# A change to a kernel

A Trainium2 kernel in Tile. Each change is traced through the code before it is run; then its result is given, and at the end why.

## The inputs

From the reference program:

~~~python
kernel_name = 'mk_sandwich_d1_jaxref_r4_da72ca'
_drawn_inputs = setup_inputs
def setup_inputs(seed: int=0):
    np.random.seed(seed)
    _w = jnp.asarray
    def _L0_attn_setup():
        import jax, jax.numpy as jnp
        import numpy as np
        DIM = 256
        DIM_HEAD = 64
        HEADS = DIM // DIM_HEAD
        B, N = (2, 512)
        LN_EPS = 1e-05
        RMS_EPS = 1e-08
        def _rmsnorm(x, gamma):
            d = x.shape[-1]
            norm = jnp.linalg.norm(x, axis=-1, keepdims=True) * d ** (-0.5)
            return x / jnp.maximum(norm, RMS_EPS) * gamma
        def _layernorm(x, gamma, beta):
            mu = jnp.mean(x, axis=-1, keepdims=True)
            var = jnp.var(x, axis=-1, keepdims=True)
            return (x - mu) * jax.lax.rsqrt(var + LN_EPS) * gamma + beta
        key = jax.random.key(seed)
        ks = jax.random.split(key, 8)
        s = DIM ** (-0.5)
        return {'x': jax.random.normal(ks[0], (B, N, DIM), dtype=jnp.float32), 'ln_gamma': jnp.ones((DIM,), jnp.float32), 'ln_beta': jnp.zeros((DIM,), jnp.float32), 'q_gamma': jnp.ones((DIM_HEAD,), jnp.float32), 'k_gamma': jnp.ones((DIM_HEAD,), jnp.float32), 'w_q': jax.random.normal(ks[1], (DIM, DIM), jnp.float32) * s, 'w_k': jax.random.normal(ks[2], (DIM, DIM), jnp.float32) * s, 'w_v': jax.random.normal(ks[3], (DIM, DIM), jnp.float32) * s, 'w_o': jax.random.normal(ks[4], (DIM, DIM), jnp.float32) * s, 'b_o': jnp.zeros((DIM,), jnp.float32)}
    _L0_attn_in = _L0_attn_setup()
    def _L0_ffn_setup():
        import jax, jax.numpy as jnp
        import numpy as np
        B, S, H, E = (2, 2048, 256, 8)
        SCALE = 0.5
        key = jax.random.key(seed)
        k1, k2 = jax.random.split(key)
        x = jax.random.normal(k1, (B, S, H), dtype=jnp.float32)
        gate_w = jax.random.normal(k2, (E, H), dtype=jnp.float32) * 0.02
        coeff = SCALE * (1.0 + 0.05 * jnp.arange(E, dtype=jnp.float32))
        expert_w = coeff[:, None, None] * jnp.eye(H, dtype=jnp.float32)
        return {'x': x, 'gate_w': gate_w, 'expert_w': expert_w}
    _L0_ffn_in = _L0_ffn_setup()
    _d = {'L0_attn_x': _L0_attn_in['x'], 'L0_attn_ln_gamma': _L0_attn_in['ln_gamma'], 'L0_attn_ln_beta': _L0_attn_in['ln_beta'], 'L0_attn_q_gamma': _L0_attn_in['q_gamma'], 'L0_attn_k_gamma': _L0_attn_in['k_gamma'], 'L0_attn_w_q': _L0_attn_in['w_q'], 'L0_attn_w_k': _L0_attn_in['w_k'], 'L0_attn_w_v': _L0_attn_in['w_v'], 'L0_attn_w_o': _L0_attn_in['w_o'], 'L0_attn_b_o': _L0_attn_in['b_o'], 'L0_ffn_gate_w': _L0_ffn_in['gate_w'], 'L0_ffn_expert_w': _L0_ffn_in['expert_w']}
    _x0 = _d['L0_attn_x']
    _d['L0_attn_x'] = jax.random.normal(jax.random.fold_in(jax.random.key(seed), 1), (2, 2048, 256), dtype=_x0.dtype)
    del _x0
    return _d
def setup_inputs(seed=0):
    import zlib
    import numpy as np
    out = dict(_drawn_inputs(seed))
    spreads = {'L0_attn_ln_gamma': (1.0, 0.2),
     'L0_attn_ln_beta': (0.0, 0.1),
     'L0_attn_q_gamma': (1.0, 0.2),
     'L0_attn_k_gamma': (1.0, 0.2),
     'L0_attn_b_o': (0.0, 0.1)}
    factors = {}
    for name, (base, spread) in spreads.items():
        noise = np.random.default_rng([zlib.crc32(name.encode()), seed]).standard_normal(out[name].shape)
        drawn = base * np.exp(spread * noise) if base else spread * noise
        out[name] = jnp.asarray(drawn.astype(out[name].dtype))
    for name, factor in factors.items():
        out[name] = (out[name] * factor).astype(out[name].dtype)
    return out
~~~

## The kernel

This version passes the check below. Parts that the changes do not touch are left out, as marked.

~~~python
# ... lines 1 to 4 stand in the diff
from concourse.masks import make_identity, make_upper_triangular
from concourse._compat import with_exitstack
F32 = mybir.dt.float32
I32 = mybir.dt.int32
U32 = mybir.dt.uint32
AF = mybir.ActivationFunctionType
ALU = mybir.AluOpType
AX = mybir.AxisListType
# ... lines 13 to 32 left out
):
    nc = tc.nc
    P = 128
    B, N, D = x.shape
    E = gate_w.shape[0]
    DH = q_gamma.shape[0]
    H = D // DH
    NCH = D // P
    NT = N // P
    NTT = B * NT
    KB = 512
    NKB = N // KB
    QT4 = KB // P
    XG = 4
    HP = P // DH
    const = ctx.enter_context(tc.tile_pool(name="const", bufs=1))
# ... lines 49 to 52 left out
    def load_x(g, pool, tag="xg", bufs=2):
# ... lines 54 to 77 left out
    early = ctx.enter_context(ExitStack())
    raw = early.enter_context(tc.tile_pool(name="raw_w", bufs=2))
# ... lines 80 to 97 left out
    bo = const.tile([P, D], F32, tag="bo", name="bo")
# ... lines 99 to 110 left out
    nc.scalar.activation(bound, gmx2, AF.Sqrt, scale=float(DH))
# ... lines 112 to 117 left out
    def turn_weight(w, pt, dst):
# ... lines 119 to 123 left out
        nc.vector.tensor_copy(dst, pt.rearrange("p (i o) c -> p i (o c)", i=NCH))
    psum_w = early.enter_context(
        tc.tile_pool(name="psum_w", bufs=2, space=bass.MemoryType.PSUM)
    )
    for i, (w, name) in enumerate(((wq_raw, "pt_wq"), (wk_raw, "pt_wk"))):
        pt = psum_w.tile([P, KB // P, P], F32, tag="ps_w", name=name)
        turn_weight(w, pt, wqkT[:, :, i, :])
    early.close()
# ... lines 132 to 137 left out
    def choose(small, pg, t, pick=None):
# ... lines 139 to 144 left out
        if pick is None:
# ... lines 146 to 148 left out
    def bounded_path():
        psum = path.enter_context(
            tc.tile_pool(name="psum_b", bufs=1, space=bass.MemoryType.PSUM)
# ... lines 152 to 155 left out
        small = path.enter_context(tc.tile_pool(name="small_b", bufs=8))
        kv = path.enter_context(tc.tile_pool(name="kv", bufs=2))
        path.enter_context(
            tc.manual_schedule(
                engines={
                    mybir.EngineType.PE,
                    mybir.EngineType.DVE,
# ... lines 163 to 167 left out
        wk = path.enter_context(tc.tile_pool(name="wk", bufs=2))
        route = path.enter_context(tc.tile_pool(name="route", bufs=1))
        dram = path.enter_context(
            tc.tile_pool(name="dram", bufs=1, space=bass.MemoryType.DRAM)
# ... lines 172 to 174 left out
        before = route.tile([P, P], F32, tag="before", name="before")
# ... lines 176 to 181 left out
        def turn_values():
            turn_weight(wv_raw, four(ps_m("pt_wv")), wvT)
            yield
        def turn_rest():
            nc.gpsimd.tensor_scalar(g_q8, g_q, DH**-0.5, None, ALU.mult)
            yield
            turn_weight(wo_raw, four(ps_m("pt_wo")), woT)
            turn_gate(four(ps_m("pt_gate")))
            yield
        def tables():
            make_upper_triangular(nc, before, 1.0, diag=False)
            nc.gpsimd.memset(allones, 1.0)
            for r, step, per_partition in ((col, 1, 0), (col128, P, 0), (token, P, 1)):
                nc.gpsimd.iota(
                    r,
                    [[step, r.shape[-1]]],
                    base=0,
                    channel_multiplier=per_partition,
                    allow_small_or_imprecise_dtypes=True,
                )
            yield
        def ps_m(name):
# ... lines 204 to 209 stand in the diff
            nc.vector.tensor_scalar(t[:, :n], src, scale, shift, ALU.mult, op)
            nc.gpsimd.tensor_tensor(dst, t[:, :n], mhalf[:, :n], ALU.pow)
        def moments(src, name):
            st = small.tile([P, nc.vector.BN_STATS_DIM], F32, tag="st", name=f"st_{name}")
# ... lines 214 to 218 left out
        def norm(src, name, shift=None):
            mv, rs = moments(src, name)
            if shift is None:
                shift = small.tile([P, 1], F32, tag="shift", name=f"shift_{name}")
            if attending:
# ... lines 224 to 231 stand in the diff
        def norm_on_act(dst, src, name):
            a = small.tile([P, 4], F32, tag="onact", name=f"onact_{name}")
            total, less, square, sd = (a[:, i : i + 1] for i in range(4))
            nc.scalar.activation(dst, src, AF.Copy, accum_out=total)
            nc.scalar.activation(less, total, AF.Copy, scale=-1.0 / D)
# ... lines 237 to 244 stand in the diff
        class Batch:
            def __init__(self, b):
                self.b = b
                self.QT = [None] * NKB
# ... lines 249 to 251 left out
        def project(bt, t):
            n = f"{bt.b}_{t}"
            src = x_tile(bt.b * NT + t)
            mv, rs = moments(src, f"a{n}")
            rsqrt(rs, mv[:, 1:2], 1.0 + LN_EPS, LN_EPS * LN_EPS, ALU.add)
            yield
            xn = wk.tile([P, D], F32, tag="xn", name=f"xn_{n}")
            nc.vector.tensor_scalar(xn, src, mv[:, 0:1], rs, ALU.subtract, ALU.mult)
            yield
            pt = ps_m(f"pt_x{n}")
# ... lines 262 to 265 left out
            xnT = wk.tile([P, NCH, P], F32, tag="xnT", name=f"xnT_{n}")
            for c in range(NCH):
                nc.scalar.activation(
                    xnT[:, c, :],
                    pt[:, c * P : (c + 1) * P],
                    AF.Identity,
                    bias=b_ln[:, c : c + 1],
                    scale=g_ln[:, c : c + 1],
                )
            yield
            pqk = ps_m(f"pqk{n}")
# ... lines 277 to 284 left out
            pv = ps_m(f"pv{n}")
# ... lines 286 to 293 left out
            qk = wk.tile([P, 2 * D], F32, tag="qk", name=f"qk_{n}", bufs=4)
            nc.scalar.copy(qk, pqk)
            nc.scalar.copy(bt.V[:, t, :], pv[:, :D])
            sq = wk.tile([P, 2 * D], F32, tag="sq", name=f"sq_{n}", bufs=1)
            nc.scalar.activation(sq, qk, AF.Square)
            yield
            ss = small.tile([P, 2 * H], F32, tag="ss", name=f"ss_{n}")
            nc.vector.tensor_reduce(
                ss, sq.rearrange("p (g d) -> p g d", d=DH), AX.X, ALU.add
# ... lines 303 to 305 left out
            yield
# ... lines 307 to 310 left out
            yield
            pt = ps_m(f"pt_qk{n}")
# ... lines 313 to 317 left out
            qb, j = divmod(t, QT4)
            if bt.QT[qb] is None:
                bt.QT[qb] = kv.tile([P, NCH, KB], F32, tag="QT", name=f"QT{n}", bufs=NKB + 1)
            pt3 = pt.rearrange("p (c n) -> p c n", n=P)
            qt = bt.QT[qb][:, :, bass.ts(j, P)]
            nc.scalar.activation(
                bt.KT[:, :, cols], pt3[:, NCH : 2 * NCH, :], AF.Copy, scale=g_k
# ... lines 325 to 327 left out
            else:
                nc.scalar.activation(qt, pt3[:, :NCH, :], AF.Copy, scale=g_q8)
            bt.done.add(t)
            yield
        def expert_weights(e):
            w = load_raw(raw, expert_w[e], f"we_raw{e}")
            yield
            yield
            wt = raw.tile([P, NCH, D], F32, tag="wraw", name=f"weT{e}")
            turn_weight(w, four(ps_m(f"pt_we{e}")), wt)
            for c in range(NCH):
                own = wt[:, c, c * P : (c + 1) * P]
                nc.vector.tensor_tensor(own, own, ident, ALU.add)
            nc.sync.dma_start(out=weTd[e], in_=wt)
            yield
        weD = None
        ring = []
        rows = []
        def more_room():
            for i in range(2):
                acc = wk.tile([P, HP, KB], F32, tag="acc", name=f"rows{i}", bufs=2)
                rows.extend(acc[:, r, i : i + D] for r in range(HP) for i in range(0, KB, D))
            KT = batches[-1].KT
            ring.extend(
# ... lines 352 to 355 left out
        def load_experts():
            nonlocal weD
            v = kv.tile([P, NT, D], F32, tag="V", name="ring")
            ring.extend(v[:, i : i + NCH, :] for i in range(0, NT, NCH))
            xg = wk.tile([P, 6, D], F32, tag="rows", name="rows", bufs=1)
            rows.extend(xg[:, i, :] for i in range(6))
            weD = kv.tile([P, NCH, E, D], F32, tag="KT", name="weD")
            for e in range(E):
                nc.sync.dma_start(out=weD[:, :, e, :], in_=weTd[e])
            yield
# ... lines 366 to 371 stand in the diff
                self.exp = route.tile([P, self.S], I32, tag=f"exp{name}", name=f"exp{name}")
                self.away = route.tile([P, n], F32, tag=f"away{name}", name=f"away{name}")
                rows = dict(x2=n * P, x2n=n * P, fn=self.S * P)
                for k, v in rows.items():
                    setattr(self, k, dram.tile([v, D], F32, tag=k + name, name=k + name))
        def order(gr):
            T, S, n = gr.T, gr.S, gr.name
            ps = ps_m(f"rank{n}")
# ... lines 380 to 382 left out
            rank = ps[:, : T * E].rearrange("p (t e) -> p t e", e=E)
            count = ps[:, P : P + T * E].rearrange("p (t e) -> p t e", e=E)
            def te(name):
                return wk.tile([P, NT, E], F32, tag="te", name=f"{name}{n}", bufs=3)[:, :T, :]
            upto = te("count")
            nc.vector.tensor_copy(upto, count)
            k = 1
            while k < T:
                more = te(f"upto{k}_")
                nc.vector.tensor_copy(more[:, :k, :], upto[:, :k, :])
                nc.vector.tensor_tensor(
                    more[:, k:, :], upto[:, k:, :], upto[:, : T - k, :], ALU.add
# ... lines 395 to 397 left out
            over = wk.tile([P, E, NT], F32, tag="over", name=f"over{n}", bufs=1)[:, :, :T]
# ... lines 399 to 404 left out
            tiles = small.tile([P, E], F32, tag="tiles", name=f"tiles{n}")
            nc.vector.tensor_reduce(tiles, over, AX.X, ALU.add)
            end = tiles
            k = 1
            while k < E:
                more = small.tile([P, E], F32, tag="tiles", name=f"end{k}_{n}")
                nc.vector.tensor_copy(more[:, :k], end[:, :k])
                nc.vector.tensor_tensor(more[:, k:], end[:, k:], end[:, : E - k], ALU.add)
                end = more
                k *= 2
            start = small.tile([P, E], F32, tag="start", name=f"start{n}")
            nc.vector.tensor_tensor(start, end, tiles, ALU.subtract)
            w = te("w")
            nc.vector.tensor_tensor(w, upto, count, ALU.subtract)
            nc.vector.tensor_tensor(w, w, rank, ALU.add)
            nc.vector.scalar_tensor_tensor(
                w, start.unsqueeze(1).to_broadcast([P, T, E]), float(P), w, ALU.mult, ALU.add
# ... lines 422 to 424 left out
            nc.vector.tensor_reduce(pos, w, AX.X, ALU.add)
            nc.vector.tensor_copy(gr.pos, pos)
            yield
            sl = wk.tile([P, NT + E, E - 1], F32, tag="over", name=f"sl{n}", bufs=1)[:, :S, :]
            nc.vector.tensor_tensor(
                sl,
                end[:, : E - 1].unsqueeze(1).to_broadcast([P, S, E - 1]),
                col[:, :S].unsqueeze(2).to_broadcast([P, S, E - 1]),
                ALU.is_le,
            )
            exp = small.tile([P, NT + E], F32, tag="exp", name=f"expf{n}", bufs=1)[:, :S]
            nc.vector.tensor_reduce(exp, sl, AX.X, ALU.add)
            nc.vector.tensor_copy(gr.exp, exp)
            ge = wk.tile([P, NT, NT + E], F32, tag="ge", name=f"ge{n}", bufs=1)[:, :T, : S + 1]
            nc.vector.tensor_tensor(
                ge,
                pos.unsqueeze(2).to_broadcast([P, T, S + 1]),
                col128[:, : S + 1].unsqueeze(1).to_broadcast([P, T, S + 1]),
# ... lines 443 to 445 left out
            nc.vector.tensor_reduce(tile_1, ge, AX.X, ALU.add)
            row = small.tile([P, NT], F32, tag="row", name=f"row{n}", bufs=1)[:, :T]
            nc.vector.tensor_scalar(row, tile_1, -float(P), float(P), ALU.mult, ALU.add)
            nc.vector.tensor_tensor(row, row, pos, ALU.add)
            ids = wk.tile([P, NT, NT + E], F32, tag="ids", name=f"ids{n}", bufs=1)[:, :T, :S]
            nc.vector.tensor_tensor(ids, ge[:, :, :S], ge[:, :, 1:], ALU.subtract)
            nc.vector.tensor_tensor(
                ids, ids, token[:, :T].unsqueeze(2).to_broadcast([P, T, S]), ALU.mult
            )
            inrow = []
            for t in range(0, T, QT4):
                eq = wk.tile([P, 2 * D], F32, tag="qk", name=f"inrow{n}_{t}", bufs=4)
                inrow.append(eq.rearrange("p (t d) -> p t d", d=P))
                nc.vector.tensor_tensor(
                    inrow[-1],
                    row[:, t : t + QT4].unsqueeze(2).to_broadcast([P, QT4, P]),
                    col.unsqueeze(1).to_broadcast([P, QT4, P]),
                    ALU.is_equal,
                )
            yield
            yield
            ps = ps_m(f"src{n}")
            for t in range(T):
                nc.tensor.matmul(
                    ps[:, :S],
                    inrow[t // QT4][:, t % QT4, :],
                    ids[:, t, :],
                    start=(t == 0),
                    stop=(t == T - 1),
                )
            nc.vector.tensor_copy(gr.src, ps[:, :S])
# ... lines 477 to 486 stand in the diff
            n = f"{gr.name}{j}"
            assert ring and rows, "a tile of places with no room"
            w, xg = ring.pop(0), rows.pop(0)
            nc.gpsimd.indirect_dma_start(
                out=xg,
                out_offset=None,
                in_=gr.x2n[:, :],
# ... lines 494 to 499 left out
                engines=[mybir.EngineType.SP],
                min_val=0,
                max_val=E - 1,
            )
# ... lines 504 to 541 stand in the diff
            if attending:
                z = wk.tile([P, 2 * D], F32, tag="fg", name=f"fg{n}")
            else:
                if not free:
                    qt = kv.tile([P, NCH, KB], F32, tag="QT", name=f"fg{n}", bufs=NKB + 1)
                    free.extend(qt[:, c, :] for c in range(NCH))
                z = free.pop(0)
            o, x2 = z[:, :D], z[:, D:]
            nc.gpsimd.indirect_dma_start(
                out=o,
                out_offset=None,
                in_=gr.fn[:, :],
                in_offset=bass.IndirectOffsetOnAxis(ap=gr.pos[:, t : t + 1], axis=0),
                bounds_check=gr.S * P - 1,
# ... lines 556 to 569 stand in the diff
            for c, r, oT, rt in ends:
                rows = slice(r * DH, (r + 1) * DH)
                nc.tensor.matmul(
                    pys[:, r, c * D : (c + 1) * D],
                    oT[rows, bass.ts(j, P)],
                    woT[rows, c, :],
# ... lines 576 to 581 stand in the diff
                nc.vector.scalar_tensor_tensor(
                    z,
                    pys[:, r, c * D : (c + 1) * D],
                    rt[:, r * QT4 + j : r * QT4 + j + 1],
                    y,
                    ALU.mult,
                    ALU.add,
                )
                y = z
# ... lines 591 to 614 stand in the diff
                kept = wk.tile([P, HP, KB], F32, tag="p", name=f"kept{tt}", bufs=5)
                x2n, last = kept[:, 0, :D], kept[:, 0, D:]
            nc.scalar.activation(x2n, x2, AF.Identity, bias=shift, scale=scale)
            if gr:
# ... lines 619 to 636 stand in the diff
                    pg[:, :E],
                    xT[:, c, :],
                    gateT[:, c, :],
# ... lines 640 to 647 stand in the diff
                    queue.append((now, order(gr)))
                    queue.sort(key=lambda q: q[0])
                return
            f = None
            EB = KB // D
# ... lines 653 to 659 stand in the diff
                            nc.tensor.matmul(
                                pes[:, r].rearrange("p e d -> p (e d)"),
                                xT[:, c, :],
                                weD[:, c, e + r * EB : e + (r + 1) * EB, :].rearrange(
                                    "p e d -> p (e d)"
                                ),
# ... lines 666 to 671 stand in the diff
                pe = pes[:, e // EB % HP, e % EB, :]
                if f is None:
                    nc.vector.tensor_scalar(z, pe, pick[:, e : e + 1], None, ALU.mult)
                else:
                    nc.vector.scalar_tensor_tensor(
# ... lines 677 to 702 stand in the diff
            begun.update((g, now) for g in new)
# ... lines 704 to 711 stand in the diff
        steps = [
            (b, qb, c, kc)
            for b in range(B)
            for qb in range(NKB)
# ... lines 716 to 719 left out
        for name, first, n in (("A", 0, NT), ("B", NT, NT - QT4)):
            groups.append(Group(name, n))
            groups[-1].first = first
        queue.append((NT + NT * NKB + 4, load_experts()))
        queue.append((2, turn_values()))
        queue.append((3, turn_rest()))
        queue.append((NT + 4, tables()))
        PAIR = 2
        def fetch(g):
            load_x(g, None)
            yield
        def projected(t):
            return NT + 4 + 3 * t
        for t in range(NT):
            queue.append((projected(t), project(batches[1], t)))
        for g in range(2, NTT // XG):
            last = (g - 1) * XG - 1
            queue.append((last + 1 if last < NT else projected(last - NT) + 1, fetch(g)))
        for e in range(E):
            queue.append((NT + 2 * e, expert_weights(e)))
        queue.sort(key=lambda q: q[0])
        def ready(i):
            b, qb, c, kc = steps[i]
            return batches[b].done.issuperset({kc, *range(qb * QT4, (qb + 1) * QT4)})
        def scores(i):
            b, qb, c, kc = steps[i]
            bt = batches[b]
            s = ps_s(f"s{i}")
            for r in range(HP):
                rows = slice(r * DH, (r + 1) * DH)
                nc.tensor.matmul(
                    s[:, r, :],
                    bt.KT[rows, c, bass.ts(kc, P)],
                    bt.QT[qb][rows, c, :],
                    start=True,
                    stop=True,
                )
            p = wk.tile([P, HP, KB], F32, tag="p", name=f"p{i}", bufs=5)
            nc.scalar.activation(p, s, AF.Exp, bias=nbound)
            return p
        def block_sums(i, acc, rt):
            sm = ps_m(f"sm{i}")
            for r in range(HP):
                for j in range(QT4):
                    nc.tensor.matmul(
                        sm[:, r * QT4 + j : r * QT4 + j + 1],
                        acc[:, r, bass.ts(j, P)],
                        ones,
# ... lines 768 to 775 stand in the diff
            if kc == 0:
                first = p
            elif kc == 1:
                acc = wk.tile([P, HP, KB], F32, tag="acc", name=f"acc{i}", bufs=2)
                nc.vector.tensor_tensor(acc, first, p, ALU.add)
            else:
                nc.vector.tensor_tensor(acc, acc, p, ALU.add)
        def weigh(i, p):
            nonlocal po
            b, qb, c, kc = steps[i]
            if kc == 0:
                po = psum.tile([P, KB], F32, tag="ps_o", name=f"po{i}", bufs=1)
            for r in range(HP):
                h = c * HP + r
                nc.tensor.matmul(
                    po[r * DH : (r + 1) * DH, :],
                    batches[b].V[:, kc, h * DH : (h + 1) * DH],
                    p[:, r, :],
# ... lines 794 to 799 stand in the diff
        now = lead = 0
        while not all(ready(i) for i in range(PAIR)):
            between(now)
            now += 1
# ... lines 804 to 815 stand in the diff
            now += 1
            for i, p in zip(mine, held):
                weigh(i, p)
            held = ahead
            b, qb, c, kc = steps[mine[-1]]
            if kc == NT - 1:
# ... lines 822 to 850 stand in the diff
        )
        raw = path.enter_context(tc.tile_pool(name="raw_g", bufs=2))
        small = path.enter_context(tc.tile_pool(name="small_g", bufs=4))
        gst = path.enter_context(tc.tile_pool(name="gst", bufs=1))
# ... lines 855 to 858 left out
        def ps_s(name):
            return psum.tile([P, KB], F32, tag="ps_s", name=name, bufs=5)
        def ps_t(name):
            return psum.tile([P, KB // P, P], F32, tag="ps_t", name=name, bufs=2)
# ... lines 863 to 867 left out
        def norm_scalars(src, name):
# ... lines 869 to 873 left out
            nc.scalar.activation(sd, mv[:, 1:2], AF.Sqrt, bias=eps)
# ... lines 875 to 877 left out
        def layernorm(dst, src, name):
            mean, rs = norm_scalars(src, name)
            nc.vector.tensor_scalar(dst, src, mean, rs, ALU.subtract, ALU.mult)
        ys = [gst.tile([P, D], F32, tag=f"y{t}", name=f"y{t}") for t in range(NTT)]
        with ExitStack() as attn_ctx:
            kv = attn_ctx.enter_context(tc.tile_pool(name="kv", bufs=1))
            wk = attn_ctx.enter_context(tc.tile_pool(name="wk", bufs=2))
            def project(b):
                QT = kv.tile([P, NCH, N], F32, tag="QT", name=f"QT{b}")
# ... lines 887 to 889 left out
                def norms(t):
                    n = f"{b}_{t}"
                    x1 = wk.tile([P, D], F32, tag="x1", name=f"x1_{n}")
                    layernorm(x1, x_tile(b * NT + t), f"a{n}")
                    xn = wk.tile([P, D], F32, tag="xn", name=f"xn_{n}")
                    layernorm(xn, x1, f"b{n}")
                    xns[t] = xn
                def products(t):
                    n = f"{b}_{t}"
                    xn = xns.pop(t)
# ... lines 900 to 902 left out
                    xnT = wk.tile([P, NCH, P], F32, tag="xnT", name=f"xnT_{n}")
                    for c in range(NCH):
                        nc.scalar.activation(
                            xnT[:, c, :],
                            pt[:, c, :],
                            AF.Identity,
                            bias=b_ln[:, c : c + 1],
                            scale=g_ln[:, c : c + 1],
# ... lines 911 to 930 left out
                    sq = wk.tile([P, 2 * D], F32, tag="sq", name=f"sq_{n}", bufs=1)
                    nc.scalar.activation(sq, pqk, AF.Square)
                    ss = small.tile([P, 2 * H], F32, tag="ss", name=f"ss_{n}")
                    nc.vector.tensor_reduce(
                        ss, sq.rearrange("p (g d) -> p g d", d=DH), AX.X, ALU.add
# ... lines 936 to 980 left out
            def attend(b, QT, KT, V):
                osbs = {}
                def scores(qt, h):
                    n = f"{b}_{qt}_{h}"
                    hp, r0 = divmod(h * DH, P)
                    rows = slice(r0, r0 + DH)
                    banks = []
                    mx4 = small.tile([P, NKB], F32, tag="mx4", name=f"mx4_{n}")
                    for c in range(NKB):
                        s = ps_s(f"s{n}_{c}")
                        nc.tensor.matmul(
                            s,
                            QT[rows, hp, bass.ts(qt, P)],
                            KT[rows, hp, bass.ts(c, KB)],
                            start=True,
                            stop=True,
                        )
                        nc.vector.tensor_reduce(mx4[:, c : c + 1], s, AX.X, ALU.max)
                        banks.append(s)
                    nmx = small.tile([P, 1], F32, tag="nmx", name=f"nmx_{n}")
                    nc.vector.tensor_reduce(nmx, mx4, AX.X, ALU.max, negate=True)
                    p = wk.tile([P, N], F32, tag="p", name=f"p_{n}")
                    sum4 = small.tile([P, NKB], F32, tag="sum4", name=f"sum4_{n}")
                    for c in range(NKB):
                        nc.scalar.activation(
                            p[:, bass.ts(c, KB)],
                            banks[c],
                            AF.Exp,
                            bias=nmx,
                            accum_out=sum4[:, c : c + 1],
                        )
                    return p, sum4
                def values(qt, h, p, sum4):
# ... lines 1014 to 1040 left out
                    rt = small.tile([P, 1], F32, tag="rt", name=f"rt_{n}")
# ... lines 1042 to 1047 left out
                def project_out(qt):
                    n = f"{b}_{qt}"
                    osb = osbs.pop(qt)
                    pt = ps_t(f"pt_o{n}")
                    for c in range(NCH):
                        nc.tensor.transpose(pt[:, c, :], osb[:, c * P : (c + 1) * P], ident)
                    oT = wk.tile([P, NCH, P], F32, tag="oT", name=f"oT_{n}")
                    nc.scalar.copy(oT, pt[:, :NCH, :])
                    py = ps_s(f"py{n}")
                    for c in range(NCH):
                        nc.tensor.matmul(
                            py[:, :D],
                            oT[:, c, :],
                            woT[:, c, :],
                            start=(c == 0),
                            stop=(c == NCH - 1),
                        )
                    nc.vector.tensor_tensor(ys[b * NT + qt], py[:, :D], bo, ALU.add)
                units = [(qt, h) for qt in range(NT) for h in range(H)]
                held = scores(*units[0])
                for i, (qt, h) in enumerate(units):
                    ahead = scores(*units[i + 1]) if i + 1 < len(units) else None
# ... lines 1070 to 1076 left out
        ffn = path.enter_context(tc.tile_pool(name="ffn", bufs=3))
        x2s, x2ns, banks, picks, fs = {}, {}, {}, {}, {}
        def residual(t):
            zn = ffn.tile([P, D], F32, tag="zn", name=f"zn{t}")
            layernorm(zn, ys[t], f"z{t}")
            x2 = ffn.tile([P, D], F32, tag="x2", name=f"x2_{t}", bufs=5)
            nc.gpsimd.tensor_tensor(x2, x_tile(t), zn, ALU.add)
            x2n = ffn.tile([P, D], F32, tag="x2n", name=f"x2n{t}")
            layernorm(x2n, x2, f"y{t}")
            x2s[t], x2ns[t] = x2, x2n
        def experts(t):
# ... lines 1088 to 1090 left out
            xT = ffn.tile([P, NCH, P], F32, tag="xT", name=f"xT{t}")
# ... lines 1092 to 1128 left out
        def finish(t):
            fn = ffn.tile([P, D], F32, tag="fn", name=f"fn{t}")
            layernorm(fn, fs.pop(t), f"f{t}")
            o = ffn.tile([P, D], F32, tag="o", name=f"o{t}")
            nc.gpsimd.tensor_tensor(o, x2s.pop(t), fn, ALU.add)
            nc.sync.dma_start(out=out_f[t * P : (t + 1) * P, :], in_=o)
# ... lines 1135 to 1163 left out
def kernel(**inputs):
# ... lines 1165 to 1170 left out
    arrays, args = {}, []
    for name in _INS:
        a = _np.ascontiguousarray(inputs[name])
        arrays[f"in_{name}_dram"] = a
        args.append(nc.dram_tensor(f"in_{name}_dram", a.shape, _mybir.dt.from_np(a.dtype), kind="ExternalInput").ap())
    for i, (shape, dtype) in enumerate(_OUTS):
        dt = _mybir.dt.from_np(_np.dtype(dtype))
        args.append(nc.dram_tensor(f"out_{i}_dram", shape, dt, kind="ExternalOutput").ap())
# ... lines 1179 to 1183 left out
~~~

## The check

Each version is built for the chip and then run in the instruction-level simulator with its race detector on. The run must end, and the outputs must be finite and agree with the reference within bounds. A version can fail by a data race, a semaphore race, a deadlock, NaN or inf, wrong values, a read of memory that it has not written, or a refusal by the build. The simulator fills memory that was never written with NaN and refuses most reads of bytes that still belong to an earlier tile. Tile gives a tile its slot at its first write; tiles of one tag take their slots in the order in which the code first writes them, while other ready work may be reordered; a deadlock over slots is found when the kernel is built.

## Change 1, to the kernel above

~~~diff
--- before.py
+++ after.py
@@ -1,4 +1,5 @@
 from contextlib import ExitStack
+from typing import NamedTuple
 import concourse.bass as bass
 import concourse.tile as tile
 from concourse import mybir
@@ -204,6 +205,16 @@
             return psum.tile([P, KB], F32, tag="ps_m", name=name, bufs=3)
         def ps_s(name):
             return psum.tile([P, HP, KB], F32, tag="ps_s", name=name, bufs=2)
+        class Next(NamedTuple):
+            engine: str
+            cost: float
+            wait: float = 0.2
+            take: str = ""
+            give: str = ""
+            later: bool = False
+        then = Next
+        def later(*args, **kw):
+            return Next(*args, later=True, **kw)
         def rsqrt(dst, src, scale, shift, op):
             n = src.shape[-1]
             t = small.tile([P, 2 * H], F32, tag="rs_t", name="rs_t")
@@ -224,8 +235,10 @@
                 rsqrt(rs, mv[:, 1:2], 1.0, LN_EPS, ALU.add)
                 nc.gpsimd.tensor_scalar(shift, mv[:, 0:1], rs, -1.0, ALU.mult, ALU.mult)
             else:
+                yield then("ACT", 0.2)
                 sd = small.tile([P, 1], F32, tag="sd", name=f"sd_{name}")
                 nc.scalar.activation(sd, mv[:, 1:2], AF.Sqrt, bias=eps)
+                yield then("DVE", 0.4)
                 nc.vector.reciprocal(rs, sd)
                 nc.vector.tensor_scalar(shift, mv[:, 0:1], rs, -1.0, ALU.mult, ALU.mult)
             return rs, shift
@@ -237,8 +250,10 @@
             sq = wk.tile([P, 2 * D], F32, tag="sq", name=f"sq_{name}", bufs=1)
             nc.scalar.activation(sq[:, :D], dst, AF.Square, bias=less, accum_out=square)
             nc.scalar.activation(sd, square, AF.Sqrt, bias=eps, scale=1.0 / D)
+            yield then("DVE", 0.2, give="m")
             rs = small.tile([P, 1], F32, tag="rs", name=f"rs_{name}")
             nc.vector.reciprocal(rs, sd)
+            yield then("ACT", 0.2)
             shift = small.tile([P, 1], F32, tag="shift", name=f"shift_{name}")
             nc.scalar.activation(shift, less, AF.Copy, scale=rs)
             return rs, shift
@@ -366,6 +381,7 @@
         class Group:
             def __init__(self, name, n):
                 self.name, self.T, self.S, self.met = name, n, n + E - 1, 0
+                self.left = self.S
                 self.picks = route.tile([P, n, E], F32, tag=f"picks{name}", name=f"picks{name}")
                 self.pos = route.tile([P, n], U32, tag=f"pos{name}", name=f"pos{name}")
                 self.src = route.tile([P, self.S], U32, tag=f"src{name}", name=f"src{name}")
@@ -477,10 +493,12 @@
             at = now + 1
             for j in range(S):
                 at += 0.34 if at >= len(steps) // PAIR + lead else 1
-                queue.append((at, early(places(gr, j))))
+                g = opens(early(places(gr, j)), Next("POOL", 1.3), 1, lambda: ring and rows)
+                queue.append((at, g))
             for t in range(T):
                 at += 0.5 if at >= len(steps) // PAIR + lead else 1
-                queue.append((at + 4, early(collect(gr, t))))
+                g = opens(early(collect(gr, t)), Next("POOL", 1.3), 3, lambda: not gr.left)
+                queue.append((at + 4, g))
             queue.sort(key=lambda q: q[0])
             yield
         def places(gr, j):
@@ -504,38 +522,43 @@
             nc.sync.dma_start(
                 out=w, in_=weTd[bass.ds(e, 1)].rearrange("e p c d -> p (e c) d")
             )
-            yield
+            yield later("PE", 0.3, 3.0, take="mx")
             if attending:
-                yield
+                yield later("PE", 0.3, take="mx", give="mx")
             pt = ps_m(f"pt_g{n}")
             for c in range(NCH):
                 nc.tensor.transpose(
                     pt[:, c * P : (c + 1) * P], xg[:, c * P : (c + 1) * P], ident
                 )
+            yield then("ACT", 0.4)
             xT = wk.tile([P, NCH, P], F32, tag="xT", name=f"xT{n}", bufs=4)
             nc.scalar.copy(xT, pt[:, :D].rearrange("p (c n) -> p c n", n=P))
-            yield
-            pe = ps_m(f"pe{n}")
+            rows.append(xg)
+            yield later("PE", 0.9, take="mf", give="m")
+            pe = ps_m(f"pe{n}")[:, :D]
             for c in range(NCH):
                 nc.tensor.matmul(
-                    pe[:, :D], xT[:, c, :], w[:, c, :], start=(c == 0), stop=(c == NCH - 1)
+                    pe, xT[:, c, :], w[:, c, :], start=(c == 0), stop=(c == NCH - 1)
                 )
             ring.append(w)
-            rows.append(xg)
             f = wk.tile([P, D], F32, tag="fl", name=f"f{n}", bufs=5)
-            pe = pe[:, :D]
+            yield then("ACT", 1.5 if j % 3 == 0 else 0.4, give="x")
             if attending:
                 nc.vector.tensor_copy(f, pe)
-                scale, shift = norm(f, f"f{n}")
+                yield then("DVE", 0.7, give="m")
+                scale, shift = yield from norm(f, f"f{n}")
             elif j % 3:
                 nc.scalar.copy(f, pe)
-                scale, shift = norm(f, f"f{n}")
+                yield then("DVE", 0.7, give="m")
+                scale, shift = yield from norm(f, f"f{n}")
             else:
-                scale, shift = norm_on_act(f, pe, f"f{n}")
-            yield
+                scale, shift = yield from norm_on_act(f, pe, f"f{n}")
+            yield later("ACT", 0.6)
             nc.scalar.activation(f, f, AF.Identity, bias=shift, scale=scale)
             nc.sync.dma_start(out=gr.fn[j * P : (j + 1) * P, :], in_=f)
-            yield
+            gr.left -= 1
+            yield later("", 0.0, 2.5)
+            yield later("", 0.0, give="f")
         free = []
         def collect(gr, t):
             n = f"{gr.name}{t}"
@@ -556,14 +579,15 @@
                 oob_is_err=False,
             )
             nc.sync.dma_start(out=x2, in_=gr.x2[t * P : (t + 1) * P, :])
-            yield
-            yield
+            yield later("DVE", 0.5, 3.0)
+            if attending:
+                yield later("DVE", 0.5)
             nc.vector.scalar_tensor_tensor(
                 o, x2, gr.away[:, t : t + 1], o, ALU.add, ALU.add
             )
             tt = gr.first + t
             nc.sync.dma_start(out=out_f[tt * P : (tt + 1) * P, :], in_=o)
-            yield
+            yield later("", 0.0)
         def project_out(tt, j, parts, y, tag, bufs):
             pys = ps_s(f"py{tt}")
             ends = [(c, r, *p) for c, p in parts for r in range(HP)]
@@ -576,6 +600,7 @@
                     start=True,
                     stop=True,
                 )
+            yield then("DVE", 0.5 * len(ends) + 0.7)
             for c, r, oT, rt in ends:
                 how = (tag, bufs) if (c, r) == ends[-1][:2] else ("y", 3)
                 z = wk.tile([P, D], F32, tag=how[0], name=f"y{tt}_{c}_{r}", bufs=how[1])
@@ -591,24 +616,24 @@
             return y
         firsts_of = {}
         def first_chunk(tt, j, oT, rt):
-            firsts_of[tt] = project_out(tt, j, [(0, (oT, rt))], bo, "y0", QT4)
-            yield
+            firsts_of[tt] = yield from project_out(tt, j, [(0, (oT, rt))], bo, "y0", QT4)
+            yield later("", 0.0, give="s")
         def tokens(bt, qb, j, oTs, rts, gr):
             tt = bt.b * NT + qb * QT4 + j
             parts = list(enumerate(zip(oTs, rts)))[1 if tt in firsts_of else 0 :]
-            y = project_out(tt, j, parts, firsts_of.get(tt, bo), "y", 3)
+            y = yield from project_out(tt, j, parts, firsts_of.get(tt, bo), "y", 3)
             xr = wk.tile([P, D], F32, tag="xr", name=f"xr{tt}")
             nc.sync.dma_start(out=xr, in_=x_f[tt * P : (tt + 1) * P, :])
             if gr:
                 away = gr.away[:, tt - gr.first : tt - gr.first + 1]
             else:
                 away = small.tile([P, 1], F32, tag="away", name=f"away{tt}")
-            scale, _ = norm(y, f"z{tt}", away)
-            yield
+            scale, _ = yield from norm(y, f"z{tt}", away)
+            yield later("DVE", 1.2, give="s")
             x2 = wk.tile([P, D], F32, tag="x2", name=f"x2_{tt}", bufs=4)
             nc.vector.scalar_tensor_tensor(x2, y, scale, xr, ALU.mult, ALU.add)
-            scale, shift = norm(x2, f"y{tt}")
-            yield
+            scale, shift = yield from norm(x2, f"y{tt}")
+            yield later("ACT", 0.6)
             if gr:
                 x2n = wk.tile([P, D], F32, tag="x2n", name=f"x2n{tt}")
             else:
@@ -619,18 +644,19 @@
                 rows = slice((tt - gr.first) * P, (tt - gr.first + 1) * P)
                 nc.sync.dma_start(out=gr.x2[rows, :], in_=x2)
                 nc.sync.dma_start(out=gr.x2n[rows, :], in_=x2n)
-            yield
+            yield later("PE", 0.3, take="m")
             pt = ps_m(f"pt_f{tt}")
             for c in range(NCH):
                 nc.tensor.transpose(
                     pt[:, c * P : (c + 1) * P], x2n[:, c * P : (c + 1) * P], ident
                 )
+            yield then("ACT", 0.4)
             if gr:
                 xT = wk.tile([P, NCH, P], F32, tag="xT", name=f"xT{tt}", bufs=4)
             else:
                 xT = kept[:, 1, :D].rearrange("p (c n) -> p c n", n=P)
             nc.scalar.copy(xT, pt[:, :D].rearrange("p (c n) -> p c n", n=P))
-            yield
+            yield later("PE", 0.4, take="m", give="m")
             pg = ps_m(f"pg{tt}")
             for c in range(NCH):
                 nc.tensor.matmul(
@@ -640,8 +666,9 @@
                     start=(c == 0),
                     stop=(c == NCH - 1),
                 )
+            yield then("DVE", 0.8)
             pick = choose(small, pg[:, :E], tt, gr and gr.picks[:, tt - gr.first, :])
-            yield
+            yield later("PE", 3.8, take="" if gr else "s", give="m")
             if gr:
                 gr.met += 1
                 if gr.met == gr.T:
@@ -653,7 +680,7 @@
             for e in range(E):
                 if e % (HP * EB) == 0:
                     if e:
-                        yield
+                        yield then("PE", 3.8, -1.8, take="s", give="s")
                     pes = ps_s(f"pe{tt}_{e}").rearrange("p r (e d) -> p r e d", d=D)
                     for r in range(HP):
                         for c in range(NCH):
@@ -666,6 +693,7 @@
                                 start=(c == 0),
                                 stop=(c == NCH - 1),
                             )
+                    yield then("DVE", 2.0 if e == 0 else 2.7)
                 z = last
                 if (e + 1) % (HP * EB):
                     z = wk.tile([P, D], F32, tag="f", name=f"f{tt}_{e}")
@@ -677,26 +705,42 @@
                         z, pe, pick[:, e : e + 1], f, ALU.mult, ALU.add
                     )
                 f = z
-            scale, shift = norm(f, f"f{tt}")
-            both = small.tile([P, 1], F32, tag="both", name=f"both{tt}")
-            nc.gpsimd.tensor_tensor(both, shift, away, ALU.add)
-            yield
-            nc.scalar.activation(f, f, AF.Identity, bias=both, scale=scale)
-            yield
-            nc.vector.tensor_tensor(f, f, x2, ALU.add)
+            scale, shift = yield from norm(f, f"f{tt}")
+            yield later("ACT", 0.6, give="s")
+            nc.scalar.activation(f, f, AF.Identity, bias=shift, scale=scale)
+            yield later("DVE", 0.5)
+            nc.vector.scalar_tensor_tensor(f, f, away, x2, ALU.add, ALU.add)
             nc.sync.dma_start(out=out_f[tt * P : (tt + 1) * P, :], in_=f)
-            yield
+            yield later("", 0.0)
         queue, running = [], []
         def early(g):
             firsts.add(g)
             return g
         firsts, begun = set(), {}
+        have = dict(m=3, s=2, x=4, f=4)
+        def settle(g, step):
+            if step is None or step is running:
+                nexts.pop(g, None)
+                return
+            nexts[g] = step
+            for k in step.give:
+                have[k] += 1
+        nexts = {}
+        def advance(g):
+            while True:
+                step = nexts.get(g) or opening.pop(g, None)
+                for k in step.take if step else ():
+                    have[k] -= 1
+                step = next(g, running)
+                settle(g, step)
+                if step is None or step is running or step.later:
+                    return step is not running
         def between(now):
             new = []
             while queue and queue[0][0] <= now:
                 new.append(queue.pop(0)[1])
                 if new[-1] in firsts:
-                    next(new[-1])
+                    advance(new[-1])
             old = running[:]
             running.extend(new)
             due = old + [g for g in new if g not in firsts]
@@ -704,8 +748,44 @@
             if now < NT + 4:
                 due.sort(key=lambda g: now - begun[g] != 2)
             for g in due:
-                if next(g, running) is running:
+                if not advance(g):
                     running.remove(g)
+        def finish():
+            ready, clear = {}, {}
+            while queue or running:
+                best = None
+                for rank, g in enumerate(running + [g for _, g in queue]):
+                    step = nexts.get(g) or opening.get(g) or Next("", 0.0)
+                    if any(have[k] < step.take.count(k) for k in step.take):
+                        continue
+                    if g in gates and not gates[g]():
+                        continue
+                    at = max(ready.get(g, 0.0), clear.get(step.engine, 0.0))
+                    key = (at, order_of.get(g, 0), rank)
+                    if best is None or key < best[0]:
+                        best = key, g, step
+                (at, *_), g, step = best
+                if g not in running:
+                    queue[:] = [q for q in queue if q[1] is not g]
+                    running.append(g)
+                gates.pop(g, None)
+                opening.pop(g, None)
+                end = at + step.cost
+                clear[step.engine] = end if step.engine else 0.0
+                for k in step.take:
+                    have[k] -= 1
+                step = next(g, running)
+                settle(g, step)
+                if step is running:
+                    running.remove(g)
+                else:
+                    ready[g] = end + (step.wait if step else 0.0)
+        opening, gates, order_of = {}, {}, {}
+        def opens(g, step, order, gate=None):
+            opening[g], order_of[g] = step, order
+            if gate:
+                gates[g] = gate
+            return g
         batches = [Batch(b) for b in range(B)]
         for t in range(NT):
             queue.append((t, project(batches[0], t)))
@@ -768,8 +848,10 @@
                         start=True,
                         stop=True,
                     )
+            yield then("DVE", 0.3)
             nc.vector.reciprocal(rt, sm[:, : HP * QT4])
-            yield
+            summed[0] = i
+            yield later("", 0.0)
         def add(i, p):
             nonlocal acc, first
             kc = steps[i][3]
@@ -794,6 +876,7 @@
                     start=(kc == 0),
                     stop=(kc == NT - 1),
                 )
+        summed = [None]
         po = acc = first = None
         oTs, rts = [], []
         attending = True
@@ -804,12 +887,12 @@
         held = [scores(i) for i in range(PAIR)]
         for g in range(len(steps) // PAIR):
             mine = range(g * PAIR, (g + 1) * PAIR)
-            then = [i + PAIR for i in mine if i + PAIR < len(steps)]
-            while not all(ready(i) for i in then):
+            following = [i + PAIR for i in mine if i + PAIR < len(steps)]
+            while not all(ready(i) for i in following):
                 between(now)
                 now += 1
             lead = now - g
-            ahead = [scores(i) for i in then]
+            ahead = [scores(i) for i in following]
             for i, p in zip(mine, held):
                 add(i, p)
             between(now)
@@ -822,29 +905,28 @@
                 oT = wk.tile([P, KB], F32, tag="oT", name=f"oT{g}", bufs=4)
                 nc.scalar.copy(oT, po)
                 rt = small.tile([P, HP * QT4], F32, tag="rt", name=f"rt{g}")
-                queue.append((now, block_sums(g, acc, rt)))
+                queue.append((now, opens(block_sums(g, acc, rt), Next("PE", 1.0), 0)))
                 oTs.append(oT)
                 rts.append(rt)
                 if b == B - 1 and qb == NKB - 1 and c < NCH - 1:
                     for j in range(QT4):
                         tt = b * NT + qb * QT4 + j
-                        queue.append((now + 2 + j, first_chunk(tt, j, oT, rt)))
+                        w = opens(first_chunk(tt, j, oT, rt), Next("PE", 0.5, take="s"), 0)
+                        queue.append((now + 2 + j, w))
                 if c == NCH - 1:
                     tt = b * NT + qb * QT4
                     gr = next((g for g in groups if g.first <= tt < g.first + g.T), None)
                     last = gr and tt + QT4 == gr.first + gr.T
-                    gap = 1 if last else 4 if then else 1
+                    gap = 1 if last else 4 if following else 1
                     for j in range(QT4):
-                        queue.append(
-                            (now + 1 + gap * j, tokens(batches[b], qb, j, oTs, rts, gr))
-                        )
+                        w = tokens(batches[b], qb, j, oTs, rts, gr)
+                        opens(w, Next("PE", 0.5, take="s"), 0, lambda: summed[0] == len(steps) // PAIR - 1)
+                        queue.append((now + 1 + gap * j, w))
                     oTs, rts = [], []
                 queue.sort(key=lambda q: q[0])
         attending = False
         more_room()
-        while queue or running:
-            between(now)
-            now += 1
+        finish()
     def general_path():
         psum = path.enter_context(
             tc.tile_pool(name="psum_g", bufs=1, space=bass.MemoryType.PSUM)
~~~

### Trace

1. Hunks in order.
- Import `NamedTuple`; class `Next`, `then`, `later`: host-side only.
- `norm` and `norm_on_act` gain yields and become generators (tags `sd`, `rs`, `shift`, `onact`, `sq`).
- `Group.left` is a host counter.
- `order` wraps `places` and `collect` in `opens` with gates.
- `places`: annotated yields, and `rows.append(xg)` moves earlier.
- `collect`: its second yield becomes conditional.
- `project_out`, `first_chunk`, `tokens`: annotated yields. The `both` add on gpsimd goes, and a DVE add takes `away`.
- `have`, `settle`, `advance`, `finish`, `opens`: host scheduling.
- `block_sums` sets `summed`. The list `then` becomes `following`. The final loop becomes `finish()`.

2. Generators. A function with a yield returns a generator even on its attending branch. Each printed call of `norm`, `norm_on_act` and `project_out` now reads `yield from`, so `scale, shift` still unpack. `then = Next` would collide with the old list `then`, but the three printed uses are now `following`. `opens`, `gates` and `summed` are bound before the main loop that first runs `order` or `block_sums`. No unbound name is found.

3. Attending mode. `advance` goes on through steps with `later=False` and stops at `later`, at `None` or at the end. For `places` the pauses are: after the weight DMA, the extra one, after the `xT` copy, after the norm, after the `fn` store, plus one empty pause. The old pauses stood at the same points. `tokens` also matches: after the y norm, the x2 norm, the stores, `xT`, and `choose`. Issue order before `finish` is essentially the old one.

4. `rows.append(xg)` before the product: can a later gather overwrite a live `xg`? The transposes are xg's only readers and are issued before the append; the product reads `xT`. The slice belongs to a tile whose accesses are tracked, so the next gather waits for those transposes. Closed.

5. Arithmetic at the end of `tokens`. Old: f*scale + (shift + away) + x2. New: f*scale + shift on ACT, then `scalar_tensor_tensor(f, f, away, x2, ALU.add, ALU.add)`. The sum is the same. `away` is [P, 1] SBUF and was written by `norm(y, ..., away)`. In `finish` that writer is the DVE `tensor_scalar` after `reciprocal`. The operands are legal and the values are kept.

6. Group results. `collect` gathers `gr.fn`; its gate is `not gr.left`. `left` starts at `self.S` and drops once after each `gr.fn` store is issued. For B, T=12 and S=12+8-1=19, so zero means that all 19 stores precede the gather in the code, and the DRAM tile carries the dependency. Closed.

7. PSUM counts. `ps_m` has 3 slots and m=3. `places` takes m for `pt_g`, gives it when yielding the product step, takes it again, and gives it once `pe` has been copied or used. `tokens` does likewise for `pt_f` and `pg`. At attending pauses no m is held. `block_sums` takes none: its `sm` comes first at model time 0 to 1.0, and its `reciprocal` is keyed 1.2. PE users start at 1.0 and later, and a fourth tile would need three more starts by 1.2; the costs of 0.3 and more prevent that.

8. `ps_s`: s=2 and two slots. `tokens` takes s at opening and gives it after its norm. For the ungrouped tiles 28 to 31 it takes s again for e=0..3, gives and takes at e=4, and gives at the end. The steps balance.

9. Can `finish` find no candidate, so that `best` stays `None`? If attending `places` hold f on entry, their remaining steps take nothing and return it. Started places keep their gate `ring and rows`, because `advance` never pops gates. `more_room` adds eight row slices first, and openings cost 1.3 on POOL each. A started one should clear its gate long before these run out. No starvation is found.

10. SBUF tags. `fl` has 5 slots against f=4; `xT` has 4 against x=4; `x2` has 4 for four ungrouped tiles; `p` has 5 for four `kept`. In tag `f`, the tiles live only inside one DVE burst, since e=3 and e=7 write `last`. The small tags have 8 slots for about four places and four tokens. All close.

11. Tag `y`, three slots, is not counted in `have`. For tiles 28 to 31, `firsts_of` holds chunk 0, so `project_out` has two ends: z1 and z2, both in tag `y`. z2 stays live until the `x2` instruction, which follows the step that gives s. Can the third token issue z1, z2 on DVE while z2 of tokens one and two are live? That would need four slots, with the releasing `x2` op behind it in the DVE queue: a cycle.

12. Run of the model. Token one ends its reciprocal step on DVE at E and gives s; its `x2` step is ready at E+0.2. Token three opens at `clear["PE"]` with no lower bound at E, and reaches DVE at max(PE clear + 0.7, DVE clear = E). It overtakes only if PE clear lies more than 0.5 before E. Otherwise token one, earlier in `running`, wins the tie.

13. Estimate of PE clear: block sums 1.0, tokens one and two 0.5 each, started places 0.3 and 0.9 each, and newly opened ones from 4.3 on. With three started places PE is busy to about 5.8, then newly opened places follow. E comes out near 6.4, after two DVE bursts of 1.7 and 0.4. The margin is thin, and the number of started places is not counted here. So the fault is possible, not shown.

14. Weighing. Values, counts, names and DRAM ordering hold. The riskiest access is z2 in tag `y` during `finish`, guarded only by s=2 and the `rank` tie. If it failed, the build would report a slot deadlock. The forecast is a pass, with deadlock as the main alternative.

Verdict before the run: it passes the check (chance of passing: 64 in 100).

### Result

The version deadlocked.

~~~text
DeadlockException: Deadlock detected!
Tile xr30_6757 (needed by I-6758, InstDMACopy from kernel.py::626) is waiting for a slot of tag 'xr' of pool 'wk' (bufs=2); all of that tag's slots are held by xr28_6664, xr29_6700.
Tile y30_1_1_6755 (needed by I-6756, InstTensorScalarPtr from kernel.py::607) is waiting for a slot of tag 'y' of pool 'wk' (bufs=3); all of that tag's slots are held by y28_1_1_6662, y29_1_1_6698, y30_1_0_6753.
If the tiles on a line above must be live at the same time, raise bufs= for their tag or give some of them another tag.
  line 1261, in kernel: with _tile.TileContext(nc) as tc:
~~~

## Trying a fix

Steps 11 and 12 found it: y28_1_1, y29_1_1 and y30_1_0 fill tag y, so y30_1_1 waits; xr30 waits behind xr28 and xr29 likewise. `tokens` must return s only after issuing `x2`, which frees both tags without larger buffers.

~~~diff
--- before.py
+++ after.py
@@ -630,9 +630,9 @@
                 away = small.tile([P, 1], F32, tag="away", name=f"away{tt}")
             scale, _ = yield from norm(y, f"z{tt}", away)
-            yield later("DVE", 1.2, give="s")
+            yield later("DVE", 1.2)
             x2 = wk.tile([P, D], F32, tag="x2", name=f"x2_{tt}", bufs=4)
             nc.vector.scalar_tensor_tensor(x2, y, scale, xr, ALU.mult, ALU.add)
             scale, shift = yield from norm(x2, f"y{tt}")
-            yield later("ACT", 0.6)
+            yield later("ACT", 0.6, give="s")
             if gr:
                 x2n = wk.tile([P, D], F32, tag="x2n", name=f"x2n{tt}")
~~~

With s=2, a third token now opens only after an earlier token's `x2` is issued. Two tokens need at most two `xr` slots and three `y` slots, counting the transient z1. No step between taking and returning s waits for a counted slot, so the model cannot starve there. The shifted order of places and collects could expose another slot cycle, perhaps in `ps_m` around the uncounted `sm`; a pass remains likelier. Chance of passing: 80 in 100.

The patched version passed the check.

The run confirms that the deadlock is gone; the patched version was not run on a chip. The patch cures the fault. It gives up an overlap: a token, which already held `s` past its last read of `pys` until `y` was normalised, now holds it until `x2` is normalised, which is later than the slots of `y` and `xr` need. "must return s only after issuing `x2`" is too strong: other room for `y` and `xr` could also serve. `block_sums` still takes no `m` for `sm`, so that `ps_m` count still rests on modelled times.

## Why change 1 failed

A tile takes its slot at its first write, and a tag's tiles are first written in the code's order, so the instruction that frees a slot may not stand behind the write that waits for it on an engine that keeps the code's order. DVE is among the engines of `manual_schedule`, which likely fixes that order. The old loop's `due = old + [g for g in new if g not in firsts]` put a token's `x2` before the next token's projection. In `finish` the third token's `y` writes can come before the first token's `x2`, because `give="s"` stands before that `x2`.

On a chip. The build stops while the instructions are being ordered, so no program exists and nothing reaches a chip.

The trace in hindsight. Step 11 described this very cycle. Step 13 then dropped it: "So the fault is possible, not shown". It relied on "PE is busy to about 5.8", but its own items give 1.0 + 0.5 + 0.5 + 3 × 1.2 = 5.6. It also assumed that three started places run both PE steps without a gap before token 30 opens. Step 12's condition needs PE clear more than 0.5 before E. Even 5.8 lies 0.6 before step 13's own E of 6.4, so only the newly opened places stood against the overtaking. In the failing version neither `s` nor the `rank` tie enforces the opposite: `s` returns before `x2` is issued, and the tie matters only at equal times. The patched version moves that return behind `x2`.

Step 10 went through the SBUF tags and never named `xr`. The default `bufs=2` of `wk`, the load before the norm and the reader after `give="s"` show that a third token exhausts it as well. By itself that wait closes no cycle in the printed code, since token 28's `x2` does not read `xr30`; the cycle is the one over `y`. Step 14's claim that tag `y` was "guarded only by s=2 and the `rank` tie" should have counted against a pass, since neither bounds the live `y` tiles.

To carry over. When a kernel's issue order is changed, list each tag whose tile is live across a yield, such as `xr` and `y` here. For each, check that the tag has slots for all the tiles that can be live at once, or that a count which limits them is returned only after the tile's last reader is issued. A guard that rests on estimated costs holds only for the order that those costs give.
